# A change to a kernel

A Trainium2 kernel in raw Bass. Each change is traced through the code before it is run; then its result is given, and at the end why.

## The inputs

From the reference program:

~~~python
kernel_name = 'mk_audio_tower_d1_tok_audfeat512_r4_2a58a2'
~~~

The reference program's inputs, by name, type and shape:

~~~text
x: float32 [128, 750, 32]
L0_tok_W: float32 [512, 128]
L0_tok_b: float32 [128]
L0_attn_Wq: float32 [8, 128, 64]
L0_attn_Wk: float32 [8, 128, 64]
L0_attn_Wv: float32 [8, 128, 128]
L0_attn_Wlt: float32 [1024, 128]
L0_ffn_Wr: float32 [128, 8]
L0_ffn_br: float32 [8]
L0_ffn_W1: float32 [8, 128, 512]
L0_ffn_b1: float32 [8, 512]
L0_ffn_W2: float32 [8, 512, 128]
L0_ffn_b2: float32 [8, 128]
~~~

## The kernel

This version passes the check below. Parts that the changes do not touch are left out, as marked.

~~~python
from contextlib import ExitStack
import concourse.bass as bass
from concourse import mybir
ALU = mybir.AluOpType
ACT = mybir.ActivationFunctionType
F32 = mybir.dt.float32
F32R = mybir.dt.float32r
I32 = mybir.dt.int32
AX_X = mybir.AxisListType.X
P = 128
B, L, FEAT = 128, 750, 32
PATCH, STRIDE = 16, 8
S = (L - PATCH) // STRIDE + 1
D = 128
H, E = 8, 64
NE, FF = 8, 512
FC = FF // P
EPS = 1e-5
T = B * S
# ... lines 20 to 22 left out
GB = 4
NG = B // GB
GT = GB * S
# ... lines 26 to 28 left out
CT = 512
NCH = T // CT
RT = CT // P
# ... lines 32 to 35 left out
ROWW = D + 2
TT = 512
TR = TT // P
ROOM = T + TT
TILES = 2 * T // TT + NE - 1
# ... lines 41 to 45 left out
FIN = 4
# ... lines 47 to 49 left out
SETUP = 11
assert 2 * T % TT == 0 and T % CT == 0 and GT <= 512 and HH * S == GT and H * S * D == S * H * D
def at_least(eng, sem, value):
    if isinstance(value, int) and value <= 0:
        return
    eng.wait_ge(sem, value)
# ... lines 56 to 60 left out
def exists(g):
    return not isinstance(g, int) or 0 <= g < NG
def build(nc, x, tok_w, tok_b, wq, wk, wv, wlt, wr, br, w1, b1, w2, b2, out):
    ax_dram = nc.dram_tensor("ax_scratch", (T * H * D,), F32, kind="Internal").ap()
    h_dram = nc.dram_tensor("h_scratch", (D, T), F32, kind="Internal").ap()
# ... lines 66 to 70 left out
    with ExitStack() as ctx, nc.allow_non_contiguous_dma("biases once"):
        def sb(name, shape, dt=F32, stack=ctx):
            return stack.enter_context(nc.sbuf_tensor(name, shape, dt))
        def sem(name):
            return ctx.enter_context(nc.semaphore(name))
        ident = sb("ident", [P, P])
        center = sb("center", [P, P])
        average = sb("average", [P, 1])
        ones = sb("ones", [P, P])
        before = sb("before", [P, P])
        wlt_h = sb("wlt_h", [P, AC, D], F32R)
        wlt_l = sb("wlt_l", [P, AC, D], F32R)
        w1_h = sb("w1_h", [D, NE * FF], F32R)
        w1_l = sb("w1_l", [D, NE * FF], F32R)
        loading = ExitStack()
        w2room = sb("w2room", [P, NE, WB], stack=loading)
        loading.close()
        w2s = sb("w2s", [P, NE, WB], F32R)
# ... lines 89 to 94 stand in the diff
        power = sb("power", [P, GB])
        rank = sb("rank", [P, RT, NE])
        arow0 = sb("arow0", [P, RT, H * D])
        raw = arow0[:].rearrange("p r n -> p (r n)")
        hch0 = sb("hch0", [D, CT])
        first = ExitStack()
        tokw = sb("tokw", [P, 2 * KC, D], stack=first)
        tokb = sb("tokb", [D, 1], stack=first)
# ... lines 103 to 136 left out
        first.close()
        h1tok = sb("h1tok", [P, NT, D])
        padi = sb("padi", [1, NE], I32)
        whosei = sb("whosei", [1, TILES], I32)
        wherei = sb("wherei", [1, TILES], I32)
        second = ExitStack()
        arow = [arow0, sb("arow1", [P, RT, H * D], stack=second)]
        hch = [hch0, sb("hch1", [D, CT], stack=second)]
# ... lines 145 to 163 stand in the diff
        trow = sb("trow", [P, 2, 2, RT, ROWW], stack=second)
        blank = sb("blank", [P, NE, TR, ROWW], stack=second)
        spare_rows = h1tok[:, NT - CEIL:NT].rearrange("p n d -> p (n d)")[:, 0:SPARE * TR * ROWW].rearrange(
            "p (k r w) -> p k r w", k=SPARE, r=TR)
        ebase = sb("ebase", [P, NE], stack=second)
        held = sb("held", [P, NE], stack=second)
        starts = sb("starts", [P, 1], stack=second)
        holds = sb("holds", [P, NE], stack=second)
        jump = sb("jump", [P, NE], stack=second)
        tile_no = sb("tile_no", [TILES, 1], stack=second)
        past = sb("past", [TILES, NE], stack=second)
        jumps = sb("jumps", [TILES, NE], stack=second)
        ahead = sb("ahead", [TILES, 1], stack=second)
        entry = sb("entry", [TILES, 2], stack=second)
        second.close()
# ... lines 179 to 185 left out
        hid_h = sb("hid_h", [P, FC, TT], F32R, stack=third)
        hid_l = sb("hid_l", [P, FC, TT], F32R, stack=third)
        yT = sb("yT", [D, 2, TT], stack=third)
        ytok = sb("ytok", [P, 2, TR, D], stack=third)
        third.close()
        fourth = ExitStack()
        yin = sb("yin", [P, FIN, 2, RT, D], stack=fourth)
        osb = sb("osb", [P, FIN, RT, D], stack=fourth)
# ... lines 194 to 203 stand in the diff
        cs = sem("cs")
        qkT_done, qkT_kept, pair_done, pair_kept = (sem(n) for n in ("qkT_done", "qkT_kept", "pair_done", "pair_kept"))
        split_v, split_lt, high_kept, low_kept, split_c = (sem(n) for n in (
            "split_v", "split_lt", "high_kept", "low_kept", "split_c"))
        ws_b1, ws_last, w1_based, ws_b2 = (sem(n) for n in ("ws_b1", "ws_last", "w1_based", "ws_b2"))
        x_in = [sem("x_in0"), sem("x_in1")]
        xT_done, xT_kept, h_done, h_kept, h_out = (sem(n) for n in ("xT_done", "xT_kept", "h_done", "h_kept", "h_out"))
        hc_done, sq_kept, hcs_kept, var_done, var_kept, rstd_kept, diag_kept, spread_done = (sem(n) for n in (
            "hc_done", "sq_kept", "hcs_kept", "var_done", "var_kept", "rstd_kept", "diag_kept", "spread_done"))
        xnT_kept, xnh_kept, xnl_kept, xn_done, xtokh_kept, xtokl_kept = (sem(n) for n in (
            "xnT_kept", "xnh_kept", "xnl_kept", "xn_done", "xtokh_kept", "xtokl_kept"))
        z_done, z_kept = sem("z_done"), sem("z_kept")
        score_done, peak_kept, cent_kept, exp_kept, total_kept, inv_kept = (sem(n) for n in (
            "score_done", "peak_kept", "cent_kept", "exp_kept", "total_kept", "inv_kept"))
        prob_kept, probT_done, probTh_kept, probTl_kept = (sem(n) for n in (
            "prob_kept", "probT_done", "probTh_kept", "probTl_kept"))
        mix_done, mixh_kept, mixl_kept, val_done, val_kept = (sem(n) for n in (
            "mix_done", "mixh_kept", "mixl_kept", "val_done", "val_kept"))
        val_out = [sem("val_out0"), sem("val_out1")]
# ... lines 223 to 234 stand in the diff
        table, pads_in, spares_in = (sem(n) for n in ("table", "pads_in", "spares_in"))
        tile_in = [sem(f"tile_in{i}") for i in range(XRING)]
        w1_in, w2_in = ([sem(f"{n}{i}") for i in (0, 1)] for n in ("w1_in", "w2_in"))
        xt_done, xh_kept, xl_kept = (sem(n) for n in ("xt_done", "xh_kept", "xl_kept"))
        hid_done, hidh_kept, hidl_kept, part_done = (sem(n) for n in ("hid_done", "hidh_kept", "hidl_kept", "part_done"))
        yT_kept, yt_done, ytok_kept = (sem(n) for n in ("yT_kept", "yt_done", "ytok_kept"))
        y_out = [sem("y_out0"), sem("y_out1")]
        y_in = [sem(f"y_in{i}") for i in range(FIN)]
        sum1_kept, sum2_kept = sem("sum1_kept"), sem("sum2_kept")
# ... lines 244 to 250 stand in the diff
            mm(dst, wh, vh, start=start, stop=False)
            mm(dst, wh, vl, start=False, stop=False)
            return mm(dst, wl, vh, start=False, stop=stop)
        def steps_first(eng, step):
            for g in (0, 1):
                for k in range(UN):
                    step(g, k, 0, g)
            with eng.Fori(1, NG // 2 - 1) as i:
# ... lines 259 to 266 left out
        def steps_second(eng, chunk):
# ... lines 268 to 270 left out
            with eng.Fori(1, (NCH - 3) // 2) as i:
                chunk(2 * i + 1, i, 1, True)
                chunk(2 * i + 2, i + 1, 0, True)
            chunk(NCH - 2, (NCH - 3) // 2, 1, True)
            chunk(NCH - 1, (NCH - 1) // 2, 0, False)
# ... lines 276 to 283 left out
        def tiles(eng, step):
            for n in range(XRING):
                step(n, 0, n)
            with eng.Fori(1, (TILES - 2) // XRING) as i:
                for q in range(XRING):
                    step(XRING * i + q, i, q)
            for n in range((TILES - 2) // XRING * XRING, TILES + 1):
                step(n, n // XRING, n % XRING)
        def is_tile(n):
            return not isinstance(n, int) or 0 <= n < TILES
        def pool_waits(*waits):
            for sm, v in waits:
                at_least(nc.gpsimd, sm, v)
            nc.gpsimd.sem_inc(passed, 1)
# ... lines 298 to 311 left out
        def _(sp):
            def load_x(g, i, q):
                at_least(sp, xT_done, KC * (g - 1))
                if isinstance(g, int):
# ... lines 316 to 319 left out
            def store_h(g):
                at_least(sp, h_kept, g + 1)
                dst = h_dram[:, g * GT:(g + 1) * GT] if isinstance(g, int) else h_dram[:, bass.ds(g * GT, GT)]
                sp.dma_start(dst, hT[:]).then_inc(h_out, 16)
            def load_a(c, i, q):
                at_least(sp, aT_done, AC * (c - 1))
                at_least(sp, h1_kept, c - 1)
                if isinstance(c, int):
# ... lines 328 to 334 stand in the diff
            sp.dma_start(wv_raw, wv.rearrange("h d f -> d h f")).then_inc(ws_v, 16)
            load_x(1, 0, 1)
            store_h(0)
            def step(g, k, i, q):
                nxt = g + 1
                if k == 2 and exists(g + 2):
                    load_x(g + 2, i + 1, q)
                if k == 3 and exists(nxt):
                    store_h(nxt)
                if isinstance(g, int) and g == NG - 1 and k == 0:
                    sp.wait_ge(low_kept, NE)
                    for half in (0, 1):
                        sp.wait_ge(val_out[half], 16 * (CT // GT + 1))
                    load_a(0, 0, 0)
                gv, h = back(g, k, LAG_V)
                if h % HH == HH - 1 and exists(gv):
                    half = h // HH
                    at_least(sp, val_kept, H * gv + h + 1)
                    dst = ax_in[gv * GB:(gv + 1) * GB] if isinstance(gv, int) else ax_in[bass.ds(gv * GB, GB)]
                    sp.dma_start(dst[:, :, half * HH:(half + 1) * HH, :].rearrange("b f h i -> f b (h i)"),
# ... lines 355 to 359 left out
            def chunk(c, i, q, more):
                if not isinstance(c, int) or c + 2 < NCH:
# ... lines 362 to 381 left out
            sp.wait_ge(proj_done, AC * NCH)
            sp.wait_ge(h1_kept, NCH)
# ... lines 384 to 392 left out
            for half in (0, 1):
                sp.wait_ge(scattered[half], 16 * 2 * RT * ((NCH + 1 - half) // 2))
            load_tile(0, 0, 0)
            load_tile(1, 0, 1)
            def tile(n, i, q):
                if not isinstance(n, int) or n + 2 < TILES:
                    load_tile(n + 2, i + (q + 2) // XRING, (q + 2) % XRING)
                if not isinstance(n, int) or 2 <= n + 1 < TILES:
                    load_w2(n + 1, q + 1)
                if not isinstance(n, int) or n + 2 < TILES:
                    load_w1(n + 2, q + 2)
            tiles(sp, tile)
            for half in (0, 1):
                sp.wait_ge(y_out[half], 16 * TR * ((TILES + 1 - half) // 2))
            def rows(ap, c, first):
                sl = slice(first + c * CT, first + (c + 1) * CT) if isinstance(c, int) else bass.ds(c * CT + first, CT)
                return ap[sl, :].rearrange("(p r) d -> p r d", p=P)
            def load_y(c, i, q):
                at_least(sp, sum2_kept, c - FIN + 1)
                for choice in (0, 1):
                    sp.dma_start(yin[:, q, choice], rows(y_dram, c, (1 - choice) * T)).then_inc(y_in[q], 16)
            blocks(sp, NCH, FIN, load_y)
            sp.wait_ge(sum2_kept, NCH)
        @block.gpsimd
        def _(pool):
# ... lines 418 to 422 left out
            const(pool.memset(ident[:], 0.0))
            const(pool.memset(average[:], 1.0 / D))
            const(pool.memset(center[:], -1.0 / D))
# ... lines 426 to 429 left out
            const(pool.affine_select(out=ident[:], in_=ident[:], compare_op=ALU.not_equal, fill=1.0, base=0,
                                     pattern=[[-1, P]], channel_multiplier=1))
            const(pool.affine_select(out=center[:], in_=center[:], compare_op=ALU.not_equal, fill=1.0 - 1.0 / D,
# ... lines 433 to 436 left out
            for e in range(NE):
                const(pool.memset(rank[:, :, e:e + 1], float(NE - e)))
# ... lines 439 to 441 left out
            def scale_prob(g, k):
# ... lines 443 to 446 left out
                nc.gpsimd.tensor_tensor(prob[:, k % 2], expo[:, k % 2],
                                        inv[:, k % 2].unsqueeze(2).to_broadcast([S, HH, S]), ALU.mult).then_inc(prob_kept, 1)
# ... lines 449 to 458 left out
            def step(g, k, i, q):
# ... lines 460 to 465 left out
                if isinstance(g, int) and g == 0 and k == 3:
# ... lines 467 to 475 left out
                if isinstance(g, int) and g == 1:
# ... lines 477 to 491 left out
            def lay(ins):
                laid[0] += 1
                ins.then_inc(goal_kept, 1)
                pool.wait_ge(goal_kept, laid[0])
# ... lines 496 to 505 left out
            lay(pool.memset(trow[:, :, :, :, D:ROWW], 0.0))
            lay(pool.memset(trow[:, :, :, :, D - 1:D], 1.0))
# ... lines 508 to 510 left out
                          channel_multiplier=TR))
            lay(pool.iota(spare_rows[:, :, :, D:D + 1].bitcast(I32), pattern=[[TT, SPARE], [1, TR]], base=2 * T + NE * TT,
                          channel_multiplier=TR))
            LAID = laid[0]
            assert LAID == SETUP
            for k in range(SPARE):
                row = SPARE_ROW + k * TT
# ... lines 518 to 526 stand in the diff
                nc.gpsimd.tensor_copy(trow[:, q, :, :, D:D + 1].bitcast(I32), goal[:].unsqueeze(3)).then_inc(goal_kept, 1)
                pool_waits((goal_kept, LAID + 2 * c + 1))
                nc.gpsimd.tensor_scalar(goal[:], goal[:], float(CT), None, ALU.add).then_inc(goal_kept, 1)
            def scatter(c, q, choice):
                if choice == 0:
                    pool_waits((goal_kept, LAID + 2 * c + 2), (trow_kept, c + 1), (posi_kept, c + 1))
                for r in range(RT):
                    pool.indirect_dma_start(
                        out=sorted_dram, out_offset=bass.IndirectOffsetOnAxis(ap=posi[:, q, choice, r:r + 1], axis=0),
# ... lines 536 to 545 stand in the diff
                        low_w(w2raw[:, e, :, 1], w2split[:, e, :, 0], w2split[:, e, :, 1], NE + e)
            steps_second(pool, chunk)
            for choice in (0, 1):
                scatter(NCH - 1, (NCH - 1) % 2, choice)
            def tile(n, i, q):
                m = n - 1
                if is_tile(m):
                    b = (q - 1) % XRING
                    pool_waits((tile_in[b], 16 * ((m // XRING if isinstance(m, int) else i - int(q == 0)) + 1)),
# ... lines 555 to 560 left out
            def add_second(c, i, q):
                at_least(pool, sum1_kept, c + 1)
                nc.gpsimd.tensor_tensor(osb[:, q], osb[:, q], yin[:, q, 1], ALU.add).then_inc(sum2_kept, 1)
            blocks(pool, NCH, FIN, add_second)
        @block.scalar
        def _(act):
            A = nc.scalar.activation
# ... lines 568 to 570 left out
            act.dma_start(wrs[:], wr).then_inc(ws_small, 16)
# ... lines 572 to 574 left out
            def keep_xT(g, c):
                at_least(act, xT_done, KC * g + c + 1)
                at_least(act, h_done, g)
                A(xT[:, c], front_ps[c][:, 0:GB * NROW].rearrange("p (b r) -> p b r", b=GB), ACT.Copy).then_inc(xT_kept, 1)
            def keep_h(g):
# ... lines 580 to 582 left out
                A(hT[:], front_ps[0][:, 0:GT], ACT.Identity, bias=tokb[:]).then_inc(h_kept, 1)
            def keep_sq(g):
                at_least(act, hc_done, g + 1)
                at_least(act, var_done, g)
                A(sqA[:], front_ps[1][:, 0:GT], ACT.Square).then_inc(sq_kept, 1)
            def keep_hc(g):
                at_least(act, xnT_kept, g)
                A(hcA[:], front_ps[1][:, 0:GT], ACT.Copy).then_inc(hcs_kept, 1)
            def keep_xnh(g, q):
# ... lines 592 to 594 left out
                A(xn_h[:], xnT[:, q], ACT.Copy).then_inc(xnh_kept, 1)
            def keep_xtokh(g, q):
                at_least(act, xn_done, g + 1)
                at_least(act, mix_done, UN * (g - 1))
                A(xtok_h[:, q], front_ps[1][0:S, :].rearrange("t (b d) -> t b d", b=GB), ACT.Copy).then_inc(xtokh_kept, 1)
            def keep_z(g, h, q):
                at_least(act, z_done, H * g + h + 1)
                at_least(act, score_done, UN * (g - 1))
                A(z[:, q, :, h, :], front_ps[h % 2][:, 0:GT].rearrange("d (b j) -> d b j", b=GB),
                  ACT.Copy).then_inc(z_kept, 1)
# ... lines 605 to 614 left out
            def step(g, k, i, q):
                more = exists(g + 1)
                gt, kt = back(g, k, LAG_TK)
                if exists(gt):
# ... lines 619 to 621 left out
                    A(probT_h[:, kt % 2], probT_ps[kt % 2][0:S, 0:GT].rearrange("j (h i) -> j h i", h=HH),
                      ACT.Copy).then_inc(probTh_kept, 1)
# ... lines 624 to 630 left out
                def exponentials():
                    if exists(g):
# ... lines 633 to 635 left out
                        A(expo[:, k % 2], cent[:, k % 2], ACT.Exp, scale=1.0 / E).then_inc(exp_kept, 1)
                def keep_mix():
                    gm, km = back(g, k, LAG_M)
                    if exists(gm):
# ... lines 640 to 643 left out
                        A(mix_h[:, half * HH:(half + 1) * HH, b, :],
                          mix_ps[:, 0:GT].rearrange("d (h i) -> d h i", h=HH), ACT.Copy).then_inc(mixh_kept, 1)
# ... lines 646 to 656 left out
                if exists(gv):
# ... lines 658 to 662 left out
                    A(val[:, half, :, h % HH, :], val_ps[:, 0:GT].rearrange("f (b i) -> f b i", b=GB),
                      ACT.Copy).then_inc(val_kept, 1)
# ... lines 665 to 672 left out
                if isinstance(g, int) and g == 1:
                    act.wait_ge(w1_based, k + 1)
                    A(w1_h[:, k * FF:(k + 1) * FF], raw[:, k * FF:(k + 1) * FF], ACT.Copy).then_inc(high_kept, 1)
            steps_first(act, step)
            first_part_computed(act)
            def keep_aTh(c, j):
                m = AC * c + j
# ... lines 680 to 706 stand in the diff
            for j in range(AC):
                keep_aTh(0, j)
            def chunk(c, i, q, more):
# ... lines 710 to 719 stand in the diff
                    if isinstance(c, int) and c in (1, 2) and j >= AC - 4:
                        act.wait_ge(ws_2, 16 * NE)
                        e = 4 * c + j - AC
                        A(w2split[:, e, :, 0], w2raw[:, e, :, 1], ACT.Copy).then_inc(high_kept, 1)
            steps_second(act, chunk)
            lay_pads(act, range(1, NE, 2))
            def keep_x(n, q):
                at_least(act, xt_done, n + 1)
                at_least(act, hid_done, FC * (n - 1))
                A(x_h[:, q % 2], xt_ps[:], ACT.Copy).then_inc(xh_kept, 1)
            def keep_hid(n, f):
                at_least(act, hid_done, FC * n + f + 1)
                at_least(act, part_done, FC * (n - 1) + f + 1)
                A(hid_h[:, f], hid_ps[f][:], ACT.Relu).then_inc(hidh_kept, 1)
            def keep_yT(m, b):
                at_least(act, part_done, FC * (m + 1))
                at_least(act, yt_done, m - 1)
                A(yT[:, b % 2], y_ps[b % 2][:], ACT.Identity, bias=b2t[:, b:b + 1]).then_inc(yT_kept, 1)
# ... lines 738 to 744 left out
                if is_tile(n):
                    keep_hid(n, 2)
                if is_tile(n + 1):
                    keep_x(n + 1, q + 1)
                if is_tile(n):
                    keep_hid(n, 3)
            tiles(act, tile)
# ... lines 752 to 758 stand in the diff
        @block.vector
        def _(dve):
            V = nc.vector
            dve.wait_ge(cs, 9)
            for j in range(4):
                dve.wait_ge(qkT_done, j + 1)
                V.tensor_copy(raw[0:E, 2048 + 512 * j:2048 + 512 * (j + 1)], bank[2 + j][0:E, :]).then_inc(qkT_kept, 1)
            def split_pair(j):
                dve.wait_ge(pair_done, j + 1)
                src = bank[6 + j][:].rearrange("p (h d) -> p h d", h=4)
# ... lines 769 to 772 left out
            def keep_var(g):
                at_least(dve, var_done, g + 1)
                at_least(dve, rstd_kept, g)
                V.tensor_scalar(varA[:], front_ps[0][0:S, 0:GB], EPS, None, ALU.add).then_inc(var_kept, 1)
            def keep_diag(g):
                at_least(dve, rstd_kept, g + 1)
                at_least(dve, spread_done, g)
                V.tensor_tensor(diag[:], ident[0:S, 0:S].unsqueeze(1).to_broadcast([S, GB, S]),
                                rstdA[:].unsqueeze(2).to_broadcast([S, GB, S]), ALU.mult).then_inc(diag_kept, 1)
            def keep_xnT(g, q):
# ... lines 783 to 785 left out
                V.tensor_tensor(xnT[:, q], front_ps[0][:, 0:GT], hcA[:], ALU.mult).then_inc(xnT_kept, 1)
# ... lines 787 to 812 left out
            def step(g, k, i, q):
                gs, ks = back(g, k, LAG_S)
                if exists(gs):
                    n = UN * gs + ks
                    at_least(dve, exp_kept, n + 1)
                    V.tensor_reduce(total[:, ks % 2], expo[:, ks % 2], AX_X, ALU.add).then_inc(total_kept, 1)
                sc = score_ps[k % 2][0:S, 0:GT].rearrange("i (h j) -> i h j", h=HH)
                if exists(g):
                    n = UN * g + k
                    at_least(dve, score_done, n + 1)
                    V.tensor_reduce(peak[:, k % 2], sc, AX_X, ALU.max).then_inc(peak_kept, 1)
                if exists(gs):
# ... lines 825 to 827 left out
                    V.reciprocal(inv[:, ks % 2], total[:, ks % 2]).then_inc(inv_kept, 1)
                if exists(g):
# ... lines 830 to 832 left out
                    V.tensor_tensor(cent[:, k % 2], sc, peak[:, k % 2].unsqueeze(2).to_broadcast([S, HH, S]),
# ... lines 834 to 858 left out
                if isinstance(g, int) and g == 0:
# ... lines 860 to 862 left out
            def keep_aTl(c, j):
                at_least(dve, aTh_kept, AC * c + j + 1)
                at_least(dve, proj_done, AC * c + j - TURNS + 1)
                V.tensor_tensor(aT_l[:, j % TURNS], turn_ps[j % TURNS][:], aT_h[:, j % TURNS].bitcast(F32),
                                ALU.subtract).then_inc(aTl_kept, 1)
            def keep_h1(c, i, q):
                at_least(dve, proj_done, AC * (c + 1))
                if isinstance(c, int):
                    dve.wait_ge(a_in[q], 32 * (c // 2 + 1))
# ... lines 872 to 883 stand in the diff
                step_no[0] += 1
                ins.then_inc(route, 1)
# ... lines 886 to 929 stand in the diff
            def chunk(c, i, q, more):
                after_first = not isinstance(c, int) or c > 0
                keep_h1(c, i, q)
                for j in range(AC):
                    if more:
# ... lines 935 to 960 stand in the diff
                done[0] += 1
                ins.then_inc(route, 1)
                dve.wait_ge(route, NR * NCH + done[0])
            V.tensor_copy(padi[:], base[0:1, :]).then_inc(padi_kept, 1)
            then(V.tensor_tensor(held[:], base[:], ebase[:], ALU.subtract))
            V.tensor_scalar(holds[0:MOST], held[0:MOST], starts[0:MOST, 0:1], None, ALU.is_gt).then_inc(holds_kept, 1)
            dve.wait_ge(counted, 1)
            then(V.tensor_tensor(past[:], tile_no[:].to_broadcast([TILES, NE]), cum_ps[0:TILES], ALU.is_ge))
            then(V.tensor_scalar(jump[:], ntile_ps, -float(TT), float(ROOM), ALU.mult, ALU.add))
            then(V.tensor_reduce(ahead[:], past[:], AX_X, ALU.add))
            then(V.tensor_scalar(entry[:, 0:1], ahead[:], float(NE - 1), None, ALU.min))
            then(V.tensor_tensor(jumps[:], past[:], jump[0:TILES], ALU.mult))
            then(V.tensor_reduce(ahead[:], jumps[:], AX_X, ALU.add))
            then(V.scalar_tensor_tensor(ahead[:], tile_no[:], float(TT), ahead[:], ALU.mult, ALU.add))
            V.tensor_copy(entry[:, 1:2], ahead[:]).then_inc(entries_kept, 1)
            dve.wait_ge(listed, 1)
            then(V.tensor_copy(whosei[:], row_ps[:, 0:TILES]))
            V.tensor_copy(wherei[:], row_ps[:, TILES:2 * TILES]).then_inc(table, 1)
# ... lines 979 to 985 left out
            def weigh_y(m, b):
                at_least(dve, yt_done, m + 1)
                if isinstance(m, int):
# ... lines 989 to 991 left out
                V.tensor_tensor(ytok[:, b % 2], yt_ps[:].rearrange("p (r d) -> p r d", r=TR),
                                tin[:, b, :, D + 1:D + 2].to_broadcast([P, TR, D]), ALU.mult).then_inc(ytok_kept, 1)
# ... lines 994 to 1005 left out
            def add_first(c, i, q):
                at_least(dve, y_in[q], 32 * (i + 1))
                at_least(dve, out_sent[q], 16 * i)
                res = h1tok[:, c * RT:(c + 1) * RT] if isinstance(c, int) else h1tok[:, bass.ds(c * RT, RT)]
                V.tensor_tensor(osb[:, q], yin[:, q, 0], res, ALU.add).then_inc(sum1_kept, 1)
            dve.wait_ge(res_kept, NCH)
            blocks(dve, NCH, FIN, add_first)
        @block.tensor
        def _(pe):
            pe.wait_ge(cs, 9)
            def turn_x(g, c, i, q):
# ... lines 1017 to 1019 left out
                for b in range(GB):
                    ins = nc.tensor.transpose(front_ps[c][:, b * NROW:(b + 1) * NROW],
                                              xin[:, q, b, c * P:(c + 1) * P], ident[0:NROW, 0:NROW])
                ins.then_inc(xT_done, 1)
            def embed(g):
                n = 0
                for c in range(KC):
                    at_least(pe, xT_kept, KC * g + c + 1)
                    for late in (0, 1):
                        ins = mm(front_ps[0][:, 0:GT], tokw[:, late * KC + c], xT[:, c, :, late:late + S],
# ... lines 1030 to 1032 left out
            def centre(g):
                at_least(pe, h_kept, g + 1)
                mm(front_ps[1][:, 0:GT], center[:], hT[:], start=True, stop=True).then_inc(hc_done, 1)
            def variance(g):
                at_least(pe, sq_kept, g + 1)
                for b in range(GB):
                    ins = mm(front_ps[0][0:S, b:b + 1], sqA[:, b * S:(b + 1) * S], average[:, 0:1], start=True, stop=True)
                ins.then_inc(var_done, 1)
            def spread(g):
                at_least(pe, diag_kept, g + 1)
                mm(front_ps[0][:, 0:GT], ones[0:S, :], diag[:], start=True, stop=True).then_inc(spread_done, 1)
            def turn_xn(g, q):
                at_least(pe, xnT_kept, g + 1)
                for b in range(GB):
                    ins = nc.tensor.transpose(front_ps[1][0:S, b * D:(b + 1) * D], xnT[:, q, b * S:(b + 1) * S], ident[:])
# ... lines 1048 to 1063 left out
            for j in range(4):
                for m in range(4):
                    o = (4 * j + m) * E
                    ins = nc.tensor.transpose(bank[2 + j][0:E, m * D:(m + 1) * D], raw[:, o:o + E], ident[:])
# ... lines 1068 to 1071 left out
            for j in range(2):
                for m in range(4):
# ... lines 1074 to 1076 left out
                    ins = mm(bank[6 + j][:, m * D:(m + 1) * D], qT, kT, start=True, stop=True)
# ... lines 1078 to 1083 left out
            def step(g, k, i, q):
                more = exists(g + 1)
                if exists(g):
# ... lines 1087 to 1090 left out
                    mm(score_ps[k % 2][0:S, 0:GT], xnT[:, q, b * S:(b + 1) * S], z[:, q, b, half * HH:(half + 1) * HH, :],
# ... lines 1092 to 1113 left out
                if exists(gt):
# ... lines 1115 to 1117 left out
                    for m in range(HH):
                        ins = nc.tensor.transpose(probT_ps[kt % 2][0:S, m * S:(m + 1) * S], prob[:, kt % 2, m], ident[0:S, 0:S])
# ... lines 1120 to 1139 left out
            def turn_a(c, j, q):
                m = AC * c + j
                if j == 0:
                    if isinstance(c, int):
                        pe.wait_ge(a_in[q], 32 * (c // 2 + 1))
                    else:
                        pe.wait_ge(a_in[q], 16 * (c - q + 2))
                at_least(pe, aTl_kept, m - TURNS + 1)
                for r in range(RT):
                    ins = nc.tensor.transpose(turn_ps[j % TURNS][:, r * P:(r + 1) * P], arow[q][:, r, j * P:(j + 1) * P], ident[:])
                ins.then_inc(aT_done, 1)
            def project(c, j):
                m = AC * c + j
                if j == 0:
                    at_least(pe, h1_kept, c)
                at_least(pe, aTh_kept, m + 1)
# ... lines 1156 to 1189 stand in the diff
                    mm(count_ps[:, 64 + back_by * NE:64 + RT * NE], before_r[:] if back_by == 0 else ones_r[:], m2[:, 0:n],
                       start=back_by == 0, stop=back_by == RT - 1)
# ... lines 1192 to 1197 stand in the diff
                if j >= LAG_P:
                    project(0, j - LAG_P)
            def chunk(c, i, q, more):
                for j in range(AC + LAG_P):
                    if more and j < AC:
                        turn_a(c + 1, j, 1 - q)
# ... lines 1204 to 1220 stand in the diff
            pe.wait_ge(trow_kept, NCH)
            for k in range(NE):
                mm(cum_ps[:, k:NE], ones[0:MOST, :], holds[0:MOST, 0:NE - k], start=k == 0, stop=k == NE - 1)
            mm(ntile_ps, ones[0:MOST, :], holds[0:MOST, :], start=True, stop=True).then_inc(counted, 1)
            pe.wait_ge(entries_kept, 1)
            for which in (0, 1):
                ins = mm(row_ps[:, which * TILES:(which + 1) * TILES], entry[:, which:which + 1], ident[0:TILES, 0:TILES],
                         start=True, stop=True)
            ins.then_inc(listed, 1)
            pe.wait_ge(table, 1)
            pe.wait_ge(posi_kept, NCH)
            pe.wait_ge(trow_kept, NCH)
            pe.wait_ge(res_kept, NCH)
            def turn_tile(n, i, q):
                at_least(pe, tile_in[q % XRING], 16 * (i + q // XRING + 1))
                at_least(pe, xl_kept, n)
                for r in range(TR):
                    ins = nc.tensor.transpose(xt_ps[:, r * P:(r + 1) * P], tin[:, q % XRING, r, 0:D], ident[:])
# ... lines 1239 to 1255 left out
            def turn_y(m, b):
                at_least(pe, yT_kept, m + 1)
                at_least(pe, ytok_kept, m)
                for r in range(TR):
                    ins = nc.tensor.transpose(yt_ps[:, r * D:(r + 1) * D], yT[:, b, r * P:(r + 1) * P], ident[:])
# ... lines 1261 to 1301 left out
~~~

## The check

Each version is built for the chip and then run in the instruction-level simulator with its race detector on. The run must end, and the outputs must be finite and agree with the reference within bounds. A version can fail by a data race, a semaphore race, a deadlock, NaN or inf, wrong values, a read of memory that it has not written, or a refusal by the build. The simulator fills memory that was never written with NaN and refuses most reads of bytes that still belong to an earlier tile.

## Change 1, to the kernel above

~~~diff
--- before.py
+++ after.py
@@ -89,6 +89,7 @@
         w2raw, w2split = (t[:].rearrange("p e (c h d) -> p e c h d", c=FC, h=2) for t in (w2room, w2s))
         b2T = sb("b2T", [D, NE])
         wrs = sb("wrs", [D, NE])
+        wrc = sb("wrc", [D, NE + 1])
         brs = sb("brs", [P, NE])
         before_r = sb("before_r", [P, P], F32R)
         ones_r = sb("ones_r", [P, P], F32R)
@@ -145,19 +146,20 @@
         aT_h = sb("aT_h", [P, TURNS, CT], F32R, stack=second)
         aT_l = sb("aT_l", [P, TURNS, CT], F32R, stack=second)
         h1 = sb("h1", [D, 2, CT], stack=second)
-        sqB = sb("sqB", [D, CT], stack=second)
-        hcB = sb("hcB", [D, CT], stack=second)
+        square = sb("square", [P, RT, D], stack=second)
+        lean = sb("lean", [P, RT], stack=second)
         varB = sb("varB", [P, RT], stack=second)
         rstdB = sb("rstdB", [P, 2, RT], stack=second)
+        shift = sb("shift", [P, 2, RT], stack=second)
         lg = sb("lg", [P, RT, NE], stack=second)
         eq = sb("eq", [P, RT, NE], stack=second)
         key = sb("key", [P, RT, NE], stack=second)
-        one1 = sb("one1", [P, RT, NE], stack=second)
-        one2 = sb("one2", [P, RT, NE], stack=second)
+        one = sb("one", [P, 2, RT, NE], stack=second)
         mask = sb("mask", [P, RT, NE], F32R, stack=second)
         place = sb("place", [P, RT, NE], stack=second)
         top = sb("top", [P, 8, RT], stack=second)
         base = sb("base", [P, NE], stack=second)
+        seat = sb("seat", [P, 2, RT, NE], stack=second)
         posf = sb("posf", [P, 2, RT], stack=second)
         posi = sb("posi", [P, 2, 2, RT], I32, stack=second)
         goal = sb("goal", [P, 2, RT], stack=second)
@@ -194,10 +196,10 @@
         fourth.close()
         bank = [ctx.enter_context(nc.psum_tensor(f"bank{i}", [P, 512], F32)) for i in range(8)]
         front_ps, score_ps, probT_ps, mix_ps, val_ps = bank[0:2], bank[2:4], bank[4:6], bank[6], bank[7]
-        turn_ps, proj_ps, tok_ps, res_ps = (bank[0], bank[1], bank[4], bank[7]), bank[2], bank[3], bank[3]
-        count_ps, hc_ps = bank[5], bank[6]
-        var_ps = count_ps[:, 192:192 + RT]
-        cum_ps, ntile_ps, row_ps = res_ps[:, 0:NE], res_ps[:, 64:64 + NE], hc_ps[0:1, 0:2 * TILES]
+        turn_ps, proj_ps, tok_ps, res_ps = (bank[0], bank[1], bank[4], bank[7]), bank[2], (bank[3], bank[6]), bank[3]
+        count_ps = bank[5]
+        lg_ps = count_ps[:, 0:RT * (NE + 1)].rearrange("p (r e) -> p r e", r=RT)
+        cum_ps, ntile_ps, row_ps = res_ps[:, 0:NE], res_ps[:, 64:64 + NE], bank[6][0:1, 0:2 * TILES]
         xt_ps, hid_ps, y_ps, yt_ps = bank[0], bank[1:5], bank[5:7], bank[7]
         ws_small, ws_tok, ws_qk, ws_v, ws_lt, ws_1, ws_2 = (sem(n) for n in (
             "ws_small", "ws_tok", "ws_qk", "ws_v", "ws_lt", "ws_1", "ws_2"))
@@ -223,12 +225,12 @@
         a_in = [sem("a_in0"), sem("a_in1")]
         aT_done, aTh_kept, aTl_kept, proj_done, h1_kept = (sem(n) for n in (
             "aT_done", "aTh_kept", "aTl_kept", "proj_done", "h1_kept"))
-        hc2_done, sq2_kept, hcs2_kept, var2_done, var2_kept, rstd2_kept = (sem(n) for n in (
-            "hc2_done", "sq2_kept", "hcs2_kept", "var2_done", "var2_kept", "rstd2_kept"))
+        wrc_done, wrc_kept, lean_kept, square_kept, var2_kept, rstd2_kept, shift_kept = (sem(n) for n in (
+            "wrc_done", "wrc_kept", "lean_kept", "square_kept", "var2_kept", "rstd2_kept", "shift_kept"))
         lg_done, route, mask_kept, gap_kept, gapexp_kept, count_done, posi_kept = (sem(n) for n in (
             "lg_done", "route", "mask_kept", "gap_kept", "gapexp_kept", "count_done", "posi_kept"))
-        tok_done, trow_kept, res_done, res_kept, goal_kept = (sem(n) for n in (
-            "tok_done", "trow_kept", "res_done", "res_kept", "goal_kept"))
+        trow_kept, res_done, res_kept, goal_kept = (sem(n) for n in (
+            "trow_kept", "res_done", "res_kept", "goal_kept"))
         scattered = [sem("scattered0"), sem("scattered1")]
         passed, counted, entries_kept, listed = (sem(n) for n in ("passed", "counted", "entries_kept", "listed"))
         padi_kept, holds_kept = sem("padi_kept"), sem("holds_kept")
@@ -244,7 +246,7 @@
         out_sent = [sem(f"out_sent{i}") for i in range(FIN)]
         Z_FIRST = {5: (1,), 6: (3,), 7: (6,)}
         Z_THEN = {4: (0,), 5: (2,), 6: (4, 5), 7: (7,)}
-        NR = 22
+        NR = 19
         block = ctx.enter_context(nc.Block())
         mm = nc.tensor.matmul
         def three(dst, wh, wl, vh, vl, start, stop):
@@ -328,7 +330,7 @@
                     rows, cols = ax_rows[c * CT:(c + 1) * CT, :], h_dram[:, c * CT:(c + 1) * CT]
                 else:
                     rows, cols = ax_rows[bass.ds(c * CT, CT), :], h_dram[:, bass.ds(c * CT, CT)]
-                sp.dma_start(arow[q][:], rows.rearrange("(p r) n -> p r n", p=P)).then_inc(a_in[q], 16)
+                sp.dma_start(arow[q][:], rows.rearrange("(r p) n -> p r n", p=P)).then_inc(a_in[q], 16)
                 sp.dma_start(hch[q][:], cols).then_inc(a_in[q], 16)
             load_x(0, 0, 0)
             sp.dma_start(tokw[:], tok_w.rearrange("(c p) d -> p c d", p=P)).then_inc(ws_tok, 16)
@@ -518,9 +520,7 @@
                 pool.dma_start(sorted_dram[row:row + TT, :].rearrange("(p r) w -> p r w", p=P),
                                spare_rows[:, k]).then_inc(spares_in, 16)
             def root2(c, q):
-                at_least(pool, var2_kept, c + 1)
-                at_least(pool, trow_kept, c - 1)
-                at_least(pool, mask_kept, c - 1)
+                pool_waits((var2_kept, c + 1), (trow_kept, c - 1), (mask_kept, c - 1))
                 nc.gpsimd.tensor_tensor(rstdB[:, q], varB[:], power[:], ALU.pow).then_inc(rstd2_kept, 1)
             def set_goals(c, q):
                 pool_waits((scattered[q], 16 * 2 * RT * (c // 2) if isinstance(c, int) else 8 * 2 * RT * (c - q)))
@@ -536,10 +536,11 @@
                         in_=trow[:, q, choice, r], in_offset=None).then_inc(scattered[q], 16)
             def chunk(c, i, q, more):
                 after_first = not isinstance(c, int) or c > 0
+                if after_first:
+                    scatter(c - 1, 1 - q, 0)
                 root2(c, q)
                 if after_first:
-                    for choice in (0, 1):
-                        scatter(c - 1, 1 - q, choice)
+                    scatter(c - 1, 1 - q, 1)
                 set_goals(c, q)
                 if isinstance(c, int) and c in (1, 2):
                     for e in range(4 * c - 4, 4 * c):
@@ -680,27 +681,27 @@
                 at_least(act, aT_done, m + 1)
                 at_least(act, proj_done, m - TURNS + 1)
                 A(aT_h[:, j % TURNS], turn_ps[j % TURNS][:], ACT.Copy).then_inc(aTh_kept, 1)
-            def keep_sq2(c):
-                at_least(act, hc2_done, c + 1)
-                at_least(act, var2_done, c)
-                A(sqB[:], hc_ps[:], ACT.Square).then_inc(sq2_kept, 1)
-                at_least(act, tok_done, c)
-                A(hcB[:], hc_ps[:], ACT.Copy).then_inc(hcs2_kept, 1)
+            def keep_squares(c, q):
+                at_least(act, lean_kept, c + 1)
+                at_least(act, rstd2_kept, c)
+                for r in range(RT):
+                    ins = A(square[:, r], tok_ps[q][:, r * D:(r + 1) * D], ACT.Square, scale=D ** -0.5, bias=lean[:, r:r + 1],
+                            accum_out=varB[:, r:r + 1])
+                ins.then_inc(square_kept, 1)
             def keep_trow(c, q):
-                at_least(act, tok_done, c + 1)
-                at_least(act, rstd2_kept, c + 1)
+                at_least(act, shift_kept, c + 1)
                 at_least(act, scattered[q], 16 * 2 * RT * (c // 2) if isinstance(c, int) else 8 * 2 * RT * (c - q))
                 act.wait_ge(goal_kept, SETUP)
                 for r in range(RT):
-                    ins = A(trow[:, q, :, r, 0:D - 1], tok_ps[:, r * D:(r + 1) * D - 1].unsqueeze(1).to_broadcast([P, 2, D - 1]),
-                            ACT.Copy, scale=rstdB[:, q, r:r + 1])
+                    ins = A(trow[:, q, :, r, 0:D - 1], tok_ps[q][:, r * D:(r + 1) * D - 1].unsqueeze(1).to_broadcast([P, 2, D - 1]),
+                            ACT.Identity, scale=rstdB[:, q, r:r + 1], bias=shift[:, q, r:r + 1])
                 ins.then_inc(trow_kept, 1)
-            def keep_res(c):
+            def keep_res(c, q):
                 at_least(act, res_done, c + 1)
                 if isinstance(c, int) and c == 1:
                     act.wait_ge(spares_in, 16 * SPARE)
                 dst = h1tok[:, c * RT:(c + 1) * RT] if isinstance(c, int) else h1tok[:, bass.ds(c * RT, RT)]
-                A(dst, res_ps[:].rearrange("p (r d) -> p r d", r=RT), ACT.Copy).then_inc(res_kept, 1)
+                A(dst, tok_ps[q][:].rearrange("p (r d) -> p r d", r=RT), ACT.Copy).then_inc(res_kept, 1)
             def keep_gapexp(c):
                 at_least(act, gap_kept, c + 1)
                 A(top[:, 3], top[:, 2], ACT.Exp).then_inc(gapexp_kept, 1)
@@ -710,10 +711,10 @@
                 for j in range(AC):
                     if more:
                         keep_aTh(c + 1, j)
-                    if j == 1:
-                        keep_sq2(c)
+                    if j == 2:
+                        keep_res(c, q)
                     if j == 3:
-                        keep_res(c)
+                        keep_squares(c, q)
                     if j == AC - 1:
                         keep_trow(c, q)
                         keep_gapexp(c)
@@ -752,7 +753,7 @@
             def send(c, i, q):
                 at_least(act, sum2_kept, c + 1)
                 sl = slice(c * CT, (c + 1) * CT) if isinstance(c, int) else bass.ds(c * CT, CT)
-                act.dma_start(out[sl, :].rearrange("(p r) d -> p r d", p=P), osb[:, q]).then_inc(out_sent[q], 16)
+                act.dma_start(out[sl, :].rearrange("(r p) d -> p r d", p=P), osb[:, q]).then_inc(out_sent[q], 16)
             blocks(act, NCH, FIN, send)
             for q in range(FIN):
                 act.wait_ge(out_sent[q], 16 * ((NCH - q + FIN - 1) // FIN))
@@ -872,12 +873,15 @@
                 else:
                     dve.wait_ge(a_in[q], 16 * (c - q + 2))
                 at_least(dve, res_done, c - 1)
-                V.tensor_tensor(h1[:, q].rearrange("d (r p) -> d r p", r=RT), proj_ps[:].rearrange("d (r p) -> d r p", r=RT),
-                                hch[q][:].rearrange("d (p r) -> d r p", r=RT), ALU.add).then_inc(h1_kept, 1)
+                V.tensor_tensor(h1[:, q], proj_ps[:], hch[q][:], ALU.add).then_inc(h1_kept, 1)
+            def keep_lean(c):
+                at_least(dve, lg_done, c + 1)
+                at_least(dve, square_kept, c)
+                V.tensor_copy(lean[:].unsqueeze(2), lg_ps[:, :, NE:NE + 1]).then_inc(lean_kept, 1)
             def keep_var2(c):
-                at_least(dve, var2_done, c + 1)
+                at_least(dve, square_kept, c + 1)
                 at_least(dve, rstd2_kept, c)
-                V.tensor_scalar(varB[:], var_ps, EPS, None, ALU.add).then_inc(var2_kept, 1)
+                V.tensor_scalar(varB[:], varB[:], EPS, None, ALU.add).then_inc(var2_kept, 1)
             step_no = [0]
             wide = lambda a: a.unsqueeze(2).to_broadcast([P, RT, NE])
             def link(c, ins):
@@ -886,44 +890,46 @@
                 dve.wait_ge(route, NR * c + step_no[0])
             def take_logits(c, q):
                 step_no[0] = 0
-                at_least(dve, lg_done, c + 1)
+                at_least(dve, trow_kept, c - 1)
                 at_least(dve, rstd2_kept, c + 1)
-                link(c, V.tensor_tensor(lg[:], count_ps[:, 0:RT * NE].rearrange("p (r e) -> p r e", r=RT),
-                                        wide(rstdB[:, q]), ALU.mult))
+                V.scalar_tensor_tensor(shift[:, q], lean[:], D ** 0.5, rstdB[:, q], ALU.mult, ALU.mult).then_inc(shift_kept, 1)
+                link(c, V.tensor_tensor(lg[:], lg_ps[:, :, 0:NE], wide(rstdB[:, q]), ALU.mult))
                 link(c, V.tensor_tensor(lg[:], lg[:], brs[:].unsqueeze(1).to_broadcast([P, RT, NE]), ALU.add))
             def largest(c, which):
                 m = top[:, which]
                 link(c, V.tensor_reduce(m, lg[:], AX_X, ALU.max))
                 link(c, V.tensor_tensor(eq[:], lg[:], wide(m), ALU.is_equal))
-            def first_of_equals(c, which, one):
+            def first_of_equals(c, which):
                 kk = top[:, 4 + which]
                 link(c, V.tensor_tensor(key[:], eq[:], rank[:], ALU.mult))
                 link(c, V.tensor_reduce(kk, key[:], AX_X, ALU.max))
-                link(c, V.tensor_tensor(one[:], rank[:], wide(kk), ALU.is_equal))
+                link(c, V.tensor_tensor(one[:, 1 - which], rank[:], wide(kk), ALU.is_equal))
             def without_first(c):
-                link(c, V.scalar_tensor_tensor(lg[:], one1[:], -3.0e38, lg[:], ALU.mult, ALU.add))
+                link(c, V.scalar_tensor_tensor(lg[:], one[:, 1], -3.0e38, lg[:], ALU.mult, ALU.add))
             def chosen(c):
                 at_least(dve, count_done, c)
-                V.tensor_tensor(mask[:], one1[:], one2[:], ALU.add).then_inc(mask_kept, 1)
+                V.tensor_tensor(mask[:], one[:, 0], one[:, 1], ALU.add).then_inc(mask_kept, 1)
                 V.tensor_tensor(top[:, 2], top[:, 1], top[:, 0], ALU.subtract).then_inc(gap_kept, 1)
-            def weigh(c):
+            def weigh(c, q):
                 at_least(dve, gapexp_kept, c + 1)
+                at_least(dve, scattered[q], 16 * 2 * RT * (c // 2) if isinstance(c, int) else 8 * 2 * RT * (c - q))
+                dve.wait_ge(goal_kept, SETUP)
+                gate = [trow[:, q, choice, :, D + 1:D + 2] for choice in (0, 1)]
+                ratio = top[:, 3].unsqueeze(2)
                 link(c, V.tensor_scalar(top[:, 6], top[:, 3], 1.0, None, ALU.add))
-                link(c, V.reciprocal(top[:, 7], top[:, 6]))
-                link(c, V.tensor_tensor(top[:, 6], top[:, 7], top[:, 3], ALU.mult))
+                link(c, V.reciprocal(gate[1], top[:, 6].unsqueeze(2)))
+                V.tensor_tensor(gate[0], gate[1], ratio, ALU.mult)
             def rows_of(c, q):
                 at_least(dve, count_done, c + 1)
-                dve.wait_ge(goal_kept, SETUP)
                 link(c, V.tensor_tensor(place[:], count_ps[:, 64:64 + RT * NE].rearrange("p (r e) -> p r e", r=RT),
                                         base[:].unsqueeze(1).to_broadcast([P, RT, NE]), ALU.add))
                 link(c, V.tensor_tensor(base[:], count_ps[:, 128:128 + NE], base[:], ALU.add))
-                link(c, V.tensor_tensor(one2[:], one2[:], place[:], ALU.mult))
-                link(c, V.tensor_reduce(posf[:, 0], one2[:], AX_X, ALU.add))
-                link(c, V.tensor_tensor(one1[:], one1[:], place[:], ALU.mult))
-                link(c, V.tensor_reduce(posf[:, 1], one1[:], AX_X, ALU.add))
-                at_least(dve, scattered[q], 16 * 2 * RT * (c // 2) if isinstance(c, int) else 8 * 2 * RT * (c - q))
-                V.tensor_copy(trow[:, q, :, :, D + 1:D + 2], top[:, 6:8].unsqueeze(3))
+                link(c, V.tensor_tensor(seat[:], one[:], place[:].unsqueeze(1).to_broadcast([P, 2, RT, NE]), ALU.mult))
+                link(c, V.tensor_reduce(posf[:], seat[:], AX_X, ALU.add))
                 V.tensor_copy(posi[:, q], posf[:]).then_inc(posi_kept, 1)
+            dve.wait_ge(wrc_done, 1)
+            V.memset(wrc[:, NE:NE + 1], -(D ** -1.5)).then_inc(wrc_kept, 1)
+            V.tensor_copy(wrc[:, 0:NE], count_ps[:, 0:NE]).then_inc(wrc_kept, 1)
             for j in range(AC):
                 keep_aTl(0, j)
             CHOSEN = 13
@@ -935,26 +941,27 @@
                         keep_aTl(c + 1, j)
                     if j == 0 and after_first:
                         step_no[0] = CHOSEN
-                        weigh(c - 1)
+                        weigh(c - 1, 1 - q)
                         rows_of(c - 1, 1 - q)
                         assert step_no[0] == NR, step_no
-                    if j == 3:
+                    if j == 2:
+                        keep_lean(c)
+                    if j == 4:
                         keep_var2(c)
-                    if j == 4:
+                    if j == 5:
                         take_logits(c, q)
                         largest(c, 0)
-                    if j == 5:
-                        first_of_equals(c, 0, one1)
+                    if j == 6:
+                        first_of_equals(c, 0)
                         without_first(c)
-                    if j == 6:
                         largest(c, 1)
                     if j == AC - 1:
-                        first_of_equals(c, 1, one2)
+                        first_of_equals(c, 1)
                         chosen(c)
                         assert step_no[0] == CHOSEN, step_no
             steps_second(dve, chunk)
             step_no[0] = CHOSEN
-            weigh(NCH - 1)
+            weigh(NCH - 1, (NCH - 1) % 2)
             rows_of(NCH - 1, (NCH - 1) % 2)
             done = [0]
             def then(ins):
@@ -1156,34 +1163,21 @@
                 at_least(pe, aTl_kept, m + 1)
                 three(proj_ps[:], wlt_h[:, j], wlt_l[:, j], aT_h[:, j % TURNS], aT_l[:, j % TURNS],
                       j == 0, j == AC - 1).then_inc(proj_done, 1)
-            def centre2(c, q):
+            def turn_h(c, q):
+                at_least(pe, trow_kept, c - 1)
+                at_least(pe, res_kept, c - 1)
+                for r in range(RT):
+                    ins = nc.tensor.transpose(tok_ps[q][:, r * D:(r + 1) * D], h1[:, q, r * P:(r + 1) * P], ident[:])
+                ins.then_inc(res_done, 1)
+            def logits(c, q):
                 at_least(pe, h1_kept, c + 1)
-                at_least(pe, hcs2_kept, c)
-                mm(hc_ps[:], center[:], h1[:, q], start=True, stop=True).then_inc(hc2_done, 1)
-            def variance2(c):
-                at_least(pe, sq2_kept, c + 1)
-                at_least(pe, posi_kept, c)
+                at_least(pe, mask_kept, c)
                 for r in range(RT):
-                    ins = mm(var_ps[:, r:r + 1], sqB[:, r * P:(r + 1) * P], average[:, 0:1], start=True, stop=True)
-                ins.then_inc(var2_done, 1)
-            def logits(c):
-                at_least(pe, hcs2_kept, c + 1)
-                at_least(pe, var2_kept, c + 1)
-                for r in range(RT):
-                    ins = mm(count_ps[:, r * NE:(r + 1) * NE], hcB[:, r * P:(r + 1) * P], wrs[:], start=True, stop=True)
+                    ins = mm(lg_ps[:, r], h1[:, q, r * P:(r + 1) * P], wrc[:], start=True, stop=True)
                 ins.then_inc(lg_done, 1)
-            def turn_tok(c):
-                at_least(pe, res_kept, c + 1)
-                for r in range(RT):
-                    ins = nc.tensor.transpose(tok_ps[:, r * D:(r + 1) * D], hcB[:, r * P:(r + 1) * P], ident[:])
-                ins.then_inc(tok_done, 1)
-            def turn_res(c, q):
-                at_least(pe, trow_kept, c)
-                for r in range(RT):
-                    ins = nc.tensor.transpose(res_ps[:, r * D:(r + 1) * D], h1[:, q, r * P:(r + 1) * P], ident[:])
-                ins.then_inc(res_done, 1)
             def count(c):
                 at_least(pe, mask_kept, c + 1)
+                at_least(pe, posi_kept, c)
                 m2 = mask[:].rearrange("p r e -> p (r e)")
                 for back_by in range(RT):
                     n = (RT - back_by) * NE
@@ -1192,6 +1186,7 @@
                 for r in range(RT):
                     ins = mm(count_ps[:, 128:128 + NE], ones_r[:], mask[:, r], start=r == 0, stop=r == RT - 1)
                 ins.then_inc(count_done, 1)
+            mm(count_ps[:, 0:NE], center[:], wrs[:], start=True, stop=True).then_inc(wrc_done, 1)
             for j in range(AC + LAG_P):
                 if j < AC:
                     turn_a(0, j, 0)
@@ -1204,17 +1199,11 @@
                     if j == 0 and (not isinstance(c, int) or c > 0):
                         count(c - 1)
                     if j == 1:
-                        centre2(c, q)
-                    if j == 3:
-                        variance2(c)
-                    if j == 4:
-                        logits(c)
-                    if j == 5:
-                        turn_tok(c)
+                        logits(c, q)
+                        turn_h(c, q)
                     if more and j >= LAG_P:
                         project(c + 1, j - LAG_P)
-                    if j == 2:
-                        turn_res(c, q)
+            pe.wait_ge(wrc_kept, 2)
             steps_second(pe, chunk)
             count(NCH - 1)
             pe.wait_ge(holds_kept, 1)
~~~

### Trace

1. Hunks in order.
 - `wrc` [128, 9] is added.
 - `sqB` and `hcB` go; `square`, `lean`, `shift` and `seat` come; `one1` and `one2` merge into `one`.
 - `tok_ps` becomes banks 3 and 6; `lg_ps` is bank 5, columns 0 to 35; `var_ps` goes.
 - Semaphores are renamed, with `wrc_*`, `lean_kept`, `square_kept` and `shift_kept` new. `NR` is 19.
 - The `load_a` rows and the `send` rows become `(r p)`.
 - Pool: `root2` waits go through `pool_waits`, and the scatters are split around it.
 - ACT: `keep_squares` is new; `keep_trow` and `keep_res` change bank and position.
 - DVE: `keep_lean`, `shift`, `weigh` and `rows_of` change.
 - PE: `turn_h` and `logits` replace five functions. The wait on `posi_kept` moves to `count`.

2. Is the arithmetic the same? The `wrc` column is -(D^-1.5), so `lean` is -mean/sqrt(D). Square with scale D^-0.5 and that bias gives (h-mean)²/D, and `accum_out` sums it to the variance. `shift` is lean·sqrt(D)·rstd = -mean·rstd, which is what Identity needs. `center` is symmetric, so `center` times `wrs` gives centred router weights. The values agree.

3. Does the token order hold? The `(r p)` load puts token 512c+128r+p at partition p, column r. `hch` is no longer permuted, and `h1` follows the same order. The printed `load_y` reads slots `(p r)`, and the diff leaves the goals alone, so the result for slot (p, r) returns to yin[p, r], beside h1tok[p, r]. `send` then stores as `(r p)`. The first goal line is left out, but no changed line touches it.

4. Link counts. Up to `chosen`: 2+2+3+1+2+3 = 13 = `CHOSEN`. `weigh` gives 2 and `rows_of` gives place, base, seat and posf, 4. The total is 19 = `NR`. `one[:, 1 - which]` puts the first choice at index 1; `posf[:, 0]` is the second choice, and `gate[0]` is ratio/(1+ratio). Consistent.

5. Setup of `wrc`. PE writes bank 5 columns 0:8 and increments `wrc_done`. DVE waits for 1, fills column 8 and copies 0:8, raising `wrc_kept` to 2. PE holds at `pe.wait_ge(wrc_kept, 2)` before the first `logits`. The DVE wait stands before `keep_aTl(0, j)` and the PE matmul before `turn_a(0, ...)`, so neither blocks the other. The earlier PE wait on `wrs` lies in omitted lines.

6. Could chunk c deadlock? PE at j=1 raises `lg_done` and `res_done`. ACT j=2 takes `res_done`; DVE j=2 raises `lean_kept`; ACT j=3 raises `square_kept`; DVE j=4 raises `var2_kept`. Pool needs `posi_kept` c first, raised at DVE j=0, then runs `root2`. DVE j=5 raises `shift_kept`, and ACT j=7 writes `trow`. No edge runs backward.

7. Buffer reuse.
 - `varB`: ACT waits `rstd2_kept` c. Closed.
 - `shift[:, q]`: DVE waits `trow_kept` c-1, the reader two chunks back. Closed.
 - `h1[:, q]`: `keep_h1` waits `res_done` c-1. `logits` precedes `turn_h` on PE, and matmuls complete in program order. Closed.
 - `tok_ps[q]`: `turn_h` waits `trow_kept` and `res_kept` c-1. Squares come before the `trow` increment on ACT. Closed.
 - `trow` gates and `posi[:, q]`: the `scattered[q]` wait moved into `weigh`, ahead of both. Closed.
 - `row_ps` in bank 6 and `cum_ps` in bank 3 follow `pe.wait_ge(trow_kept, NCH)`. Closed.

8. Space. `sqB` and `hcB` gave 4096 bytes; square 2048, lean 16, shift 32 and seat 256 replace them. The scoped part shrinks, and the persistent part gains `wrc`, whose own size is 36 bytes.

9. Bank 5 now. PE writes it in `logits` (columns 0 to 35) and in `count` (64 to 95 and 128 to 135). DVE reads it in `keep_lean`, `take_logits` and `rows_of`. Does each PE write wait for each DVE read? `count(c)` waits `mask_kept` c+1, after the logit reads of c, and `posi_kept` c, after `rows_of(c-1)`. Those are ordered.

10. `logits(c)` remains. Its waits are `at_least(pe, h1_kept, c + 1)` and `at_least(pe, mask_kept, c)`. Take c=1.
 - PE j=0: `turn_a(2,0)`, then `count(0)`, raising `count_done` to 1.
 - PE j=1: `turn_a(2,1)`, then `logits(1)`, needing `h1_kept` 2 and `mask_kept` 1.
 - DVE: `keep_h1(1)` raises `h1_kept` to 2; `keep_aTl(2,0)`, `weigh(0)`; then `rows_of(0)` waits `count_done` 1 and reads `count_ps[:, 64:96]` and `count_ps[:, 128:136]`.
 
 `mask_kept` 1 came in chunk 0. Both PE waits are met before `rows_of(0)` has read anything.

11. Does some other edge order them? `turn_a(2,1)` has m=17 and, with the four turn banks, waits `aTl_kept` 14, met in chunk 0. `project(2, ...)` at j=1 would come after `logits`, and its first `aTl` precedes `rows_of` on DVE anyway. `turn_h` comes after `logits`. The only signal after `rows_of(0)` is `posi_kept` 1, which PE now first needs in `count(1)`, a chunk later. The removed `variance2` had `at_least(pe, posi_kept, c)` ahead of that chunk's first bank 5 write.

12. Do disjoint columns save it? The Trainium skill (PSUM page) says two engines on one bank and quadrant collide even at different addresses, that hardware does not arbitrate, and that guarding must be by bank and quadrant. Both accesses span all 128 partitions. The DVE read starts at `count_done`; PE has only four transposes before `logits`, while DVE makes two linked reads. Overlap is likely as well as unordered. c=11 and c=22 repeat it.

13. Weighing. Arithmetic, counts, reuse and liveness close. The open fault is PE `logits(c)` writing bank 5 against DVE `rows_of(c-1)` reading it with no edge, from chunk 1 on. The forecast is a data race of the PSUM bank kind; a pass would require the checker to look at bytes only, since the columns are disjoint.

Verdict before the run: it fails with a data race (chance of passing: 23 in 100).

### Result

The version failed with a data race.

~~~text
PsumBankConflict: PSUM bank conflict (core 0): DVE READ(bank5) and the earlier PE WRITE(bank5) both use PSUM bank 5, partitions 0-31, and nothing orders them: the earlier instruction is PE instruction #4453 and engine DVE is only synchronized with PE instructions through #4445.
Prior Instruction I-7475 :  PE Matmult out=[dt.float32@bank5_set+27:[[512, 128], [1, 9]]] in=[dt.float32@wrc_set:[[9, 128], [1, 9]], dt.float32@h1_set+896:[[1024, 128], [1, 128]]] start_tensor_calc=True stop_tensor_calc=True tile_size=(128, 128) tile_position=(0, 0)  update:S[lg_done]++1
Current Instruction I-4825 : DVE TensorTensor wait:S[count_done]>=1 out=[dt.float32@place_set:[[32, 128], [1, 32]]] in=[dt.float32@bank5_set+64:[[512, 128], [1, 32]], dt.float32@base_set:[[8, 128], [0, 4], [1, 8]]] op=AluOpType.add  update:S[route]++1
~~~

## Trying a fix

Step 10 found this: PE's lg_ps write at bank5+27 from h1+896 is `logits(1)`, r=3; DVE's `count_done`>=1 read at bank5+64 is the place line in `rows_of(0)`. `logits(c)` needs `posi_kept` c before its first write; `count(c)` waits too late.

~~~diff
--- before.py
+++ after.py
@@ -1173,4 +1173,5 @@
                 at_least(pe, h1_kept, c + 1)
                 at_least(pe, mask_kept, c)
+                at_least(pe, posi_kept, c)
                 for r in range(RT):
                     ins = mm(lg_ps[:, r], h1[:, q, r * P:(r + 1) * P], wrc[:], start=True, stop=True)
~~~

The increment of `posi_kept` follows both bank 5 reads of `rows_of(c-1)` on DVE, so `logits(c)` now starts after them. DVE reaches it with `count(c-1)` and `turn_a(c+1, 0)`, both issued earlier on PE, so no cycle appears; `logits(0)` gets no new wait. No count or space changes. The remaining risk is a second fault behind the first, likely where the rearranged scoped buffers meet left-out lines. Chance of passing: 80 in 100.

The patched version passed the check.

The run confirms that the wait in `logits` cures the fault and that no second one shows; the patched version was not run on a chip. The wait in `count` now adds nothing, since `logits(c)` comes first. `logits(c)` no longer overlaps `rows_of(c-1)`, and `turn_h(c)`, which touches bank 3 or 6, is held behind it in PE's queue. Calling `logits` at a later `j` would not be enough alone: the last chunk has no `turn_a` or `project` whose waits could order it after `rows_of`.

## Why change 1 failed

Two engines that use one PSUM bank and quadrant have to be ordered, even at disjoint columns; the Trainium skill's PSUM page gives this rule. Before the change, `variance2` stood ahead of `logits` with `at_least(pe, posi_kept, c)`. The page reports error 1004 and mostly wrong data for colliding reads, so a chip run in which the accesses overlap could go wrong (not run).

The trace in hindsight. The forecast was right. Steps 10 and 12 decided it.

Step 11 is false in "that chunk's first bank 5 write": `count(c - 1)` at j=0 writes bank 5 earlier, and `variance2` was the first write after it. Step 11 is also false in "The only signal after `rows_of(0)` is `posi_kept` 1": `keep_aTl(2,1)` raises `aTl_kept` to 18 after it, but PE waits for that value after `logits(1)`, so the conclusion holds. Step 1 is false for `keep_trow` in "change bank and position": it stays at `j == AC - 1`; `keep_res` moves, from 3 to 2.

The failing result settles the doubt left in step 13, that the checker might look at bytes only: it reported the bank. Step 3 rested on a left-out goal line and step 5 on left-out PE waits for `wrs`; step 11 took `TURNS` as four from the four `turn_ps` banks. The patched version's pass speaks against a further fault there.

To carry over. When a change removes a PE function or moves its wait, list every other engine's read or write of that PSUM bank in the same quadrants and check that each remaining PE write there is still ordered with those accesses, even where the columns are disjoint.
